# A change to a kernel

A Trainium2 kernel in Tile for eight cores. Each change is traced through the code before it is run; then its result is given, and at the end why.

## The inputs

From the reference program:

~~~python
kernel_name = 'mk_xattn_seq_d2_seqx_r8_c1c2a3'
~~~

The reference program's inputs, by name, type and shape, before any split over the cores:

~~~text
x: bfloat16 [128, 64, 160]
ctx_2048: bfloat16 [128, 64, 256]
L0_xattn_Wq: bfloat16 [160, 160]
L0_xattn_Wk: bfloat16 [160, 256]
L0_xattn_Wv: bfloat16 [160, 256]
L0_xattn_Wk_ip: bfloat16 [160, 256]
L0_xattn_Wv_ip: bfloat16 [160, 256]
L0_xattn_Wo: bfloat16 [160, 160]
L0_xattn_bo: bfloat16 [160]
L1_xattn_a1_wq: bfloat16 [160, 1280]
L1_xattn_a1_wk: bfloat16 [160, 1280]
L1_xattn_a1_wv: bfloat16 [160, 1280]
L1_xattn_a1_wo: bfloat16 [1280, 160]
L1_xattn_a1_bo: bfloat16 [160]
L1_xattn_a2_wq: bfloat16 [160, 1280]
L1_xattn_a2_wk: bfloat16 [256, 1280]
L1_xattn_a2_wv: bfloat16 [256, 1280]
L1_xattn_a2_wo: bfloat16 [1280, 160]
L1_xattn_a2_bo: bfloat16 [160]
L1_xattn_ff_w1: bfloat16 [160, 1280]
L1_xattn_ff_b1: bfloat16 [1280]
L1_xattn_ff_w2: bfloat16 [640, 160]
L1_xattn_ff_b2: bfloat16 [160]
L1_xattn_ln1_g: bfloat16 [160]
L1_xattn_ln1_b: bfloat16 [160]
L1_xattn_ln2_g: bfloat16 [160]
L1_xattn_ln2_b: bfloat16 [160]
L1_xattn_ln3_g: bfloat16 [160]
L1_xattn_ln3_b: bfloat16 [160]
~~~

## The kernel

This version passes the check below.

~~~python
import ml_dtypes
import numpy as np
from concourse import bass, mybir
BF = mybir.dt.bfloat16
F32 = mybir.dt.float32
I32 = mybir.dt.int32
AF = mybir.ActivationFunctionType
ALU = mybir.AluOpType
NT = 8
G = 2
TPG = NT // G
GT = TPG * 128
SHIFT = 28.0
VH = ((0, 8), (8, 16), (16, 20))
def input_shard_spec():
    return {
        "x": (("core_a", "core_b", "hbm"), None, None),
        "ctx_2048": (("core_a", "core_b", "hbm"), None, None),
    }
def kernel(tc, ins, outs):
    nc = tc.nc
    out = outs[0]
    W = {k.replace("L1_xattn_", ""): v for k, v in ins.items()}
    pools = [
        tc.tile_pool(name="const", bufs=1),
        tc.tile_pool(name="work", bufs=2),
        tc.tile_pool(name="pt", bufs=3),
        tc.tile_pool(name="small", bufs=4),
        tc.tile_pool(name="vp", bufs=3),
        tc.tile_pool(name="qk", bufs=5),
        tc.tile_pool(name="t2k", bufs=7),
        tc.tile_pool(name="psum", bufs=8, space=bass.MemoryType.PSUM),
    ]
    const, work, ptp, small, vp, qk, t2k, psum = [p.__enter__() for p in pools]
    load = {"act": 0.0, "dve": 0.0}
    def ps_f32():
        return psum.tile([128, 512], F32, tag="ps", name="ps")
    def ps_bf():
        return psum.tile([128, 1024], BF, tag="ps", name="ps")
    def ca(n):
        load["act"] += n * 0.833 + 60
    def cd(n, r=1.0):
        load["dve"] += n * 1.042 / r + 68
    def evac(o, i, n, bf=False):
        a = load["act"] + n * 0.833 + 60
        d = load["dve"] + n * 1.042 / (2 if bf else 1) + 68
        if a <= d:
            nc.scalar.copy(o, i)
            load["act"] = a
        else:
            nc.vector.tensor_copy(out=o, in_=i)
            load["dve"] = d
    ident_d = nc.inline_tensor(np.eye(128, dtype=ml_dtypes.bfloat16), name="ident_c")
    mk = np.zeros((128, 6), np.float32)
    for p in range(128):
        mk[p, (p % 32) // 8] = 1.0
        for v in range(2):
            mk[p, 4 + v] = float((p % 32) // 8 == 2 * ((p // 32) % 2) + v)
    mask_d = nc.inline_tensor(mk, name="mask_c")
    nc.scalar.preload_act_table_set("natural_log_exp_and_others")
    ident = const.tile([128, 128], BF, name="ident")
    mask = const.tile([128, 6], F32, name="mask")
    xf = W["x"][:].rearrange("b s c -> (b s) c").rearrange("(p t) c -> t p c", t=128)
    cf = W["ctx_2048"][:].rearrange("b s c -> (b s) c").rearrange("(p t) c -> t p c", t=128)
    w0 = {}
    cin = [t2k.tile([128, TPG, 256], BF, name="cin", tag="t2k") for g in range(G)]
    xin = [const.tile([128, TPG, 160], BF, name=f"xin{g}") for g in range(G)]
    for nm, kk in (("Wk", 256), ("Wq", 160), ("Wv", 256), ("Wo", 160)):
        w0[nm] = work.tile([128, 2, 256], BF, name="raw" + nm, tag="gt", bufs=4)
    nc.sync.dma_start(out=ident[:], in_=ident_d[:])
    nc.sync.dma_start(out=cin[0][:], in_=cf[:, 0:TPG])
    for nm in ("Wk", "Wq", "Wv", "Wo"):
        nc.scalar.dma_start(out=w0[nm][0:80, :, 0 : W["L0_xattn_" + nm].shape[1]], in_=W["L0_xattn_" + nm][:].rearrange("(k p) c -> p k c", p=80))
    nc.sync.dma_start(out=xin[0][:], in_=xf[:, 0:TPG])
    nc.sync.dma_start(out=mask[:], in_=mask_d[:])
    nc.sync.dma_start(out=cin[1][:], in_=cf[:, TPG:NT])
    nc.sync.dma_start(out=xin[1][:], in_=xf[:, TPG:NT])
    vec = const.tile([16, 256], BF, name="vec")
    nc.vector.memset(vec[:].bitcast(F32), 0.0)
    def bcast_row(nm):
        t = const.tile([128, 160], BF, name="bc_" + nm)
        nc.gpsimd.dma_start(t[:], W[nm][:].unsqueeze(0).broadcast_to([128, 160]))
        return t
    b_o0 = bcast_row("L0_xattn_bo")
    def load_w160(nm, n):
        t = const.tile([128, n], BF, name="w_" + nm)
        nc.sync.dma_start(out=t[:], in_=W[nm][0:128, :])
        if nm == "a1_wv":
            u = const.tile([128, 512], BF, name="wt_" + nm)
            for r, (h0, h1) in enumerate(VH):
                nc.sync.dma_start(out=u[32 * r : 32 * r + 32, 0 : (h1 - h0) * 64], in_=W[nm][128:160, h0 * 64 : h1 * 64])
            return t, u
        u = const.tile([128, 3, 128], BF, name="wt_" + nm)
        for r in range(4):
            nc.sync.dma_start(out=u[32 * r : 32 * r + 32, 0 : (13 - r) // 4, :],
                              in_=W[nm][128:160, :].rearrange("p (c n) -> p c n", n=128)[:, r:10:4, :])
        return t, u
    def load_w256(nm, n):
        t = const.tile([128, 2, n], BF, name="w_" + nm)
        nc.sync.dma_start(out=t[:], in_=W[nm][:].rearrange("(k p) n -> p k n", p=128))
        return t
    def load_wo(nm):
        t = const.tile([128, 10, 160], BF, name="w_" + nm)
        nc.sync.dma_start(out=t[:], in_=W[nm][:].rearrange("(k p) n -> p k n", p=128))
        return t
    for i, nm in enumerate(("ln1_g", "ln1_b", "ln2_g", "ln2_b", "ln3_g", "ln3_b")):
        nc.gpsimd.dma_start(vec[i : i + 1, 0:160], W[nm][:].unsqueeze(0))
        nc.gpsimd.dma_start(
            vec[i : i + 1, 160:256].rearrange("o (r c) -> o r c", r=3),
            W[nm][128:160].unsqueeze(0).unsqueeze(0).broadcast_to([1, 3, 32]),
        )
    nc.gpsimd.dma_start(vec[6:16, 0:128], W["ff_b1"][:].rearrange("(r c) -> r c", r=10))
    wk2 = load_w256("a2_wk", 1280)
    wv2 = load_w256("a2_wv", 1280)
    wq1 = load_w160("a1_wq", 1280)
    wk1 = load_w160("a1_wk", 1280)
    wv1 = load_w160("a1_wv", 1280)
    b_a1 = bcast_row("a1_bo")
    b_a2 = bcast_row("a2_bo")
    b_f2 = bcast_row("ff_b2")
    wo1 = load_wo("a1_wo")
    wq2 = load_w160("a2_wq", 1280)
    wo2 = load_wo("a2_wo")
    wf1 = load_w160("ff_w1", 1280)
    wf2 = const.tile([128, 5, 160], BF, name="wf2")
    nc.sync.dma_start(out=wf2[:], in_=W["ff_w2"][:].rearrange("(k p) n -> p k n", p=128))
    v0blk = const.tile([128, NT * 2, 10, 18], BF, name="v0blk")
    nc.vector.memset(v0blk[:].bitcast(F32), 0.0)
    nc.vector.memset(v0blk[0:64, :, :, 8:9], 1.0)
    nc.vector.memset(v0blk[64:128, :, :, 17:18], 1.0)
    NPT = 6
    ptb = [const.tile([128, 8, 128], BF, name=f"ptb{i}") for i in range(NPT)]
    for t in ptb:
        nc.gpsimd.memset(t[:].bitcast(F32), 0.0)
    ptn = [0]
    vcol = const.tile([128, 32], F32, name="vcol")
    def wT(nm, nk):
        t = const.tile([128, nk, 256], BF, name="T" + nm)
        raw = w0[nm]
        width = W["L0_xattn_" + nm].shape[1]
        ps = ps_bf()
        for k in range(nk):
            kw = min(128, width - 128 * k)
            for b in range(2):
                nc.tensor.transpose(ps[0:kw, k * 256 + 80 * b : k * 256 + 80 * b + 80], raw[0:80, b, 128 * k : 128 * k + kw], ident[0:80, 0:80])
        for k in range(nk):
            kw = min(128, width - 128 * k)
            if kw < 128:
                nc.vector.memset(t[:, k, :].bitcast(F32), 0.0)
            nc.vector.tensor_copy(out=t[0:kw, k, 0:160], in_=ps[0:kw, k * 256 : k * 256 + 160])
            nc.vector.tensor_copy(
                out=t[0:kw, k, 160:256].rearrange("p (r c) -> p r c", r=3),
                in_=ps[0:kw, k * 256 + 128 : k * 256 + 160].unsqueeze(1).broadcast_to([kw, 3, 32]),
            )
        return t
    xres = const.tile([128, NT, 160], F32, name="xres")
    rzall = const.tile([128, 3, NT, 20], F32, name="rzall")
    y = xin
    perm = const.tile([128, 2, 192], BF, name="perm")
    nc.gpsimd.memset(perm[:].bitcast(F32), 0.0)
    for sh in range(2):
        nc.gpsimd.tensor_copy(out=perm[:, sh, 64:128], in_=ident[:, sh:128:2])
    ctxT = [const.tile([128, 2, GT], BF, name=f"ctxT{g}") for g in range(G)]
    T0 = {}
    st = [dict() for _ in range(G)]
    def ln_a(g, li, bias, pr, newton=False):
        d = st[g]
        if pr == 0:
            d[("nh", li)] = t2k.tile([128, TPG, 256], BF, name="nh", tag="t2k")
            if li == 3:
                d["xb"] = t2k.tile([128, TPG, 256], BF, name="xb", tag="t2k")
        nh = d[("nh", li)]
        mv = small.tile([128, 2, 2], F32, name="mv")
        for k in range(2):
            sx = small.tile([128, 6], F32, name="st")
            nc.vector.bn_stats(out=sx[:], in_=xres[:, g * TPG + 2 * pr + k, :])
            nc.vector.bn_aggr(out=mv[:, k, :], in_=sx[:])
            cd(160)
            cd(10)
        rstd = small.tile([128, 2], F32, name="rstd")
        if newton:
            ve = small.tile([128, 2], F32, name="ve")
            ta = small.tile([128, 2], F32, name="ta")
            nc.vector.tensor_scalar(out=ve[:], in0=mv[:, :, 1], scalar1=1e-5, scalar2=None, op0=ALU.add)
            nc.vector.tensor_scalar(out=ta[:].bitcast(I32), in0=ve[:].bitcast(I32), scalar1=1, scalar2=None, op0=ALU.logical_shift_right)
            nc.vector.tensor_scalar(out=rstd[:].bitcast(I32), in0=ta[:].bitcast(I32), scalar1=-1, scalar2=0x5F3759DF, op0=ALU.mult, op1=ALU.add)
            for _ in range(3):
                nc.vector.tensor_tensor(out=ta[:], in0=rstd[:], in1=rstd[:], op=ALU.mult)
                nc.vector.scalar_tensor_tensor(out=ta[:], in0=ta[:], scalar=-0.5, in1=ve[:], op0=ALU.mult, op1=ALU.mult)
                nc.vector.scalar_tensor_tensor(out=rstd[:], in0=ta[:], scalar=1.5, in1=rstd[:], op0=ALU.add, op1=ALU.mult)
            cd(700)
        else:
            lnv = small.tile([128, 2], F32, name="lnv")
            nc.scalar.activation(lnv[:], mv[:, :, 1], AF.Ln, bias=1e-5)
            nc.scalar.activation(rstd[:], lnv[:], AF.Exp, scale=-0.5)
            ca(200)
        for k in range(2):
            i = 2 * pr + k
            xt = xres[:, g * TPG + i, :]
            kw = dict(scalar1=mv[:, k, 0:1], scalar2=rstd[:, k : k + 1], op0=ALU.subtract, op1=ALU.mult)
            nc.vector.tensor_scalar(out=nh[:, i, 0:128], in0=xt[:, 0:128], **kw)
            nc.vector.tensor_scalar(out=nh[:, i, 128:256].rearrange("p (r c) -> p r c", r=4),
                                    in0=xt[:, 128:160].unsqueeze(1).broadcast_to([128, 4, 32]), **kw)
            cd(250)
            cd(60)
        for k in range(2):
            p = g * TPG + 2 * pr + k
            nc.gpsimd.tensor_tensor(out=d["xb"][:, 2 * pr + k, 0:160] if li == 3 else xres[:, p, :], in0=xres[:, p, :], in1=bias[:], op=ALU.add)
    def ln_b(g, li, t0=0, t1=TPG):
        nh = st[g][("nh", li)]
        ps = [ps_bf(), ps_bf()]
        n = (t1 - t0) * 128
        for k in range(2):
            for i in range(t0, t1):
                o = (i - t0) * 128
                nc.tensor.transpose(ps[k][:, o : o + 128], nh[:, i, 128 * k : 128 * k + 128], ident[:])
        if t0 == 0:
            st[g]["nT"] = [work.tile([128, GT], BF, name=f"nT{k}", bufs=3) for k in range(2)]
        nT = st[g]["nT"]
        c = 2 * (li - 1)
        ts = slice(128 * t0, 128 * t1)
        nc.vector.tensor_scalar(out=nT[0][:, ts], in0=ps[0][:, 0:n], scalar1=vcol[:, c : c + 1], scalar2=vcol[:, c + 1 : c + 2],
                                op0=ALU.mult, op1=ALU.add)
        nc.scalar.activation(nT[1][:, ts], ps[1][:, 0:n], AF.Identity, scale=vcol[:, 16 + c : 17 + c], bias=vcol[:, 17 + c : 18 + c])
        cd(n, 2)
        ca(n + 200)
    def unit160(items):
        banks = [ps_f32() for _ in items]
        for b, (lhs, rhs, lt, rt, w) in enumerate(items):
            nc.tensor.matmul(banks[b][:, 0:w], lt, rt, start=True, stop=False)
        for b, (lhs, rhs, lt, rt, w) in enumerate(items):
            nc.tensor.matmul(banks[b][:, 0:w], lhs, rhs, start=False, stop=True)
        return banks
    def tail_item(g, wt, c, ts=slice(0, GT)):
        w, u = wt
        nT = st[g]["nT"]
        r = slice(32 * (c % 4), 32 * (c % 4) + 32)
        return (w[:, c * 128 : c * 128 + 128], nT[0][:, ts], u[r, c // 4, :], nT[1][r, ts], ts.stop - ts.start)
    def projT_unit(g, chunks):
        chunks = sorted(chunks, key=lambda z: z[2] % 4)
        banks = unit160([tail_item(g, wt, c) for _, wt, c in chunks])
        for (dst, _, c), ps in zip(chunks, banks):
            evac(dst[:, c, :], ps[:], 512)
    def projV_unit(g, V, wv, i):
        nT = st[g]["nT"]
        w, u = wv
        ts = slice(128 * i, 128 * i + 128)
        items = []
        for r, (h0, h1) in enumerate(VH):
            n = (h1 - h0) * 64
            rs = slice(32 * r, 32 * r + 32)
            items.append((nT[0][:, ts], w[:, h0 * 64 : h1 * 64], nT[1][rs, ts], u[rs, 0:n], n))
        for (h0, h1), ps in zip(VH, unit160(items)):
            evac_v(V, i, h0, h1, ps)
    def evac_v(V, i, h0, h1, ps):
        n = (h1 - h0) * 64
        evac(V[:, i, h0:h1, 0:64], ps[:, 0:n].rearrange("p (h d) -> p h d", d=64), n)
    def new_v():
        V = vp.tile([128, TPG, 20, 65], BF, name="V", tag="V")
        nc.gpsimd.memset(V[:, :, :, 64:65], 1.0)
        return V
    def new_qk():
        return qk.tile([128, 10, GT], BF, name="QK", tag="qk")
    def seg_qkv1(g):
        d = st[g]
        def first():
            d["Q"], d["K"], d["V"] = new_qk(), new_qk(), new_v()
        units = [[("Q", c) for c in range(0, 4)], [("K", c) for c in range(0, 4)], [("Q", c) for c in range(4, 8)],
                 [("K", c) for c in range(4, 8)], [("Q", 8), ("Q", 9), ("K", 8), ("K", 9)]]
        segs = []
        for u, cs in enumerate(units):
            def f(u=u, cs=cs):
                if u == 0:
                    first()
                if u == 4:
                    for n in ("Q", "K"):
                        projT_unit(g, [(d[n], wq1 if n == "Q" else wk1, c) for n2, c in cs if n2 == n])
                else:
                    projT_unit(g, [(d[n], wq1 if n == "Q" else wk1, c) for n, c in cs])
            segs.append(f)
        for i in range(TPG):
            segs.append(lambda i=i: projV_unit(g, d["V"], wv1, i))
        return segs
    def seg_q2(g):
        d = st[g]
        segs = []
        for cs in (range(0, 4), range(4, 8), range(8, 10)):
            def f(cs=cs):
                if cs[0] == 0:
                    d["Q2"] = new_qk()
                projT_unit(g, [(d["Q2"], wq2, c) for c in cs])
            segs.append(f)
        return segs
    def seg_kv2(g):
        d = st[g]
        segs = []
        for c in range(0, 10, 2):
            def f(c=c):
                if c == 0:
                    d["K2"], d["V2"] = new_qk(), new_v()
                for cc in (c, c + 1):
                    ps = ps_f32()
                    for k in range(2):
                        nc.tensor.matmul(ps[:], wk2[:, k, cc * 128 : cc * 128 + 128], ctxT[g][:, k, :], start=(k == 0), stop=(k == 1))
                    evac(d["K2"][:, cc, :], ps[:], 512)
            segs.append(f)
        for i in range(TPG):
            def f(i=i):
                for h0, h1 in VH:
                    ps = ps_f32()
                    n = (h1 - h0) * 64
                    for k in range(2):
                        nc.tensor.matmul(ps[:, 0:n], ctxT[g][:, k, 128 * i : 128 * i + 128], wv2[:, k, h0 * 64 : h1 * 64],
                                         start=(k == 0), stop=(k == 1))
                    evac_v(d["V2"], i, h0, h1, ps)
            segs.append(f)
        return segs
    def seg_attn(g, Qn, Kn, Vn, wo, li, bias, by_dma):
        d = st[g]
        pj = [(i, j) for i in range(TPG) for j in range(10)]
        loc = {}
        def S(u):
            ps = [ps_f32(), ps_f32()]
            pt = ptb[ptn[0] % NPT]
            ptn[0] += 1
            for s, (i, j) in enumerate(pj[4 * u : 4 * u + 4]):
                for hp in range(2):
                    r = slice(64 * hp, 64 * hp + 64)
                    nc.tensor.matmul(ps[hp][:, 128 * s : 128 * s + 128], d[Kn][r, j, 128 * i : 128 * i + 128],
                                     d[Qn][r, j, 128 * i : 128 * i + 128], start=True, stop=True)
                    loc[(i, 2 * j + hp)] = (pt, 4 * hp + s)
            for hp in range(2):
                v = ps[hp][:].rearrange("p (s q) -> p s q", q=128)
                for bp in range(2):
                    r = slice(64 * bp, 64 * bp + 64)
                    nc.scalar.activation(pt[r, 4 * hp : 4 * hp + 4, r], v[r, :, r], AF.Exp, bias=-SHIFT, scale=0.125)
                    ca(256)
        def PV(i):
            on = work.tile([128, 20, 64], BF, name="On")
            d[("on", i)] = on
            for h0, h1 in ((0, 7), (7, 14), (14, 20)):
                n = h1 - h0
                po = ps_f32()
                for h in range(h0, h1):
                    pt, sl = loc[(i, h)]
                    nc.tensor.matmul(po[:, (h - h0) * 65 : (h - h0) * 65 + 65], pt[:, sl, :], d[Vn][:, i, h, :], start=True, stop=True)
                pov = po[:, 0 : n * 65].rearrange("p (j d) -> p j d", d=65)
                rz = rzall[:, li - 1, g * TPG + i, h0:h1]
                nc.vector.reciprocal(out=rz, in_=pov[:, :, 64])
                nc.vector.tensor_tensor(out=on[:, h0:h1, :], in0=pov[:, :, 0:64], in1=rz.unsqueeze(2).broadcast_to([128, n, 64]), op=ALU.mult)
                cd(n * 64)
                cd(40)
        def T(i):
            on = d[("on", i)]
            OT = work.tile([128, 10, 128], BF, name="OT", bufs=3)
            d[("OT", i)] = OT
            if by_dma:
                nc.sync.dma_start_transpose(out=OT[:], in_=on[:].rearrange("p h d -> p (h d)"))
                return
            for b in range(2):
                ps = ps_bf()
                for j in range(5):
                    nc.tensor.transpose(ps[:, j * 128 : j * 128 + 128], on[:, 2 * (5 * b + j) : 2 * (5 * b + j) + 2, :].rearrange("p j d -> p (j d)"), ident[:])
                evac(OT[:, 5 * b : 5 * b + 5, :], ps[:, 0:640].rearrange("p (j q) -> p j q", q=128), 640, True)
        def WO(i):
            p = g * TPG + i
            pw = ps_f32()
            for j in range(10):
                nc.tensor.matmul(pw[:, 0:160], d[("OT", i)][:, j, :], wo[:, j, :], start=(j == 0), stop=(j == 9))
            nc.vector.tensor_tensor(out=xres[:, p, :], in0=pw[:, 0:160], in1=xres[:, p, :], op=ALU.add)
            cd(160)
            if i % 2 == 1:
                ln_a(g, li, bias, i // 2, newton=(li == 3 and g == 1))
        return [
            lambda: (S(0), S(1)), lambda: (S(2), S(3)), lambda: (PV(0), T(0) if by_dma else None),
            lambda: (S(4), S(5)), lambda: (PV(1), T(1) if by_dma else T(0)),
            lambda: (S(6), S(7)), lambda: (WO(0), PV(2), T(2) if by_dma else T(1)),
            lambda: (S(8), S(9)), lambda: (WO(1), PV(3), T(3) if by_dma else T(2)),
            lambda: (WO(2), None if by_dma else T(3)), lambda: WO(3),
        ]
    def seg_l0(g):
        d = st[g]
        p0 = g * TPG
        def a0():
            xr = t2k.tile([128, TPG, 256], BF, name="xr", tag="t2k")
            nc.vector.tensor_copy(out=xr[:, :, 0:160], in_=xin[g][:])
            for r in range(3):
                nc.vector.tensor_copy(out=xr[:, :, 160 + 32 * r : 192 + 32 * r], in_=xin[g][:, :, 128:160])
            for i in range(TPG):
                nc.gpsimd.tensor_tensor(out=xres[:, p0 + i, :], in0=xin[g][:, i, :], in1=b_o0[:], op=ALU.add)
            ps = ps_bf()
            for k in range(2):
                for i in range(TPG):
                    nc.tensor.transpose(ps[:, k * 512 + i * 128 : k * 512 + i * 128 + 128], cin[g][:, i, 128 * k : 128 * k + 128], ident[:])
            evac(ctxT[g][:], ps[:].rearrange("p (k t) -> p k t", k=2), 1024, True)
            ps = ps_bf()
            for k in range(2):
                for i in range(TPG):
                    nc.tensor.transpose(ps[:, k * 512 + i * 128 : k * 512 + i * 128 + 128], xr[:, i, 128 * k : 128 * k + 128], ident[:])
            xT = t2k.tile([128, 2, GT], BF, name="xT", tag="t2k")
            evac(xT[:], ps[:].rearrange("p (k t) -> p k t", k=2), 1024, True)
            d["xT"] = xT
        def kq(which):
            w, src = (T0["Wk"], ctxT[g]) if which == "k0" else (T0["Wq"], d["xT"])
            dst = t2k.tile([128, 2, GT], BF, name=which, tag="t2k")
            for c in range(2):
                ps = ps_f32()
                for k in range(2):
                    nc.tensor.matmul(ps[:], w[:, k, c * 128 : c * 128 + 128], src[:, k, :], start=(k == 0), stop=(k == 1))
                evac(dst[:, c, :], ps[:], 512)
            d[which] = dst
            if which == "k0":
                km = work.tile([128, 2 * TPG, 4, 64], BF, name="km", tag="km", bufs=2)
                km1 = work.tile([128, TPG, 2, 64], BF, name="km1", bufs=2)
                for v in range(4):
                    nc.vector.tensor_scalar(out=km[:, :, v, :], in0=dst[:, 0, :].rearrange("p (b k) -> p b k", k=64),
                                            scalar1=mask[:, v : v + 1], scalar2=None, op0=ALU.mult)
                    cd(200)
                for bp in range(2):
                    r = slice(64 * bp, 64 * bp + 64)
                    for v in range(2):
                        nc.vector.tensor_scalar(out=km1[r, :, v, :], in0=dst[r, 1, :].rearrange("p (i b k) -> p i b k", b=2, k=64)[:, :, bp, :],
                                                scalar1=mask[r, 4 + v : 5 + v], scalar2=None, op0=ALU.mult)
                        cd(100)
                d["km"], d["km1"] = km, km1
        def v0():
            for bb in range(2):
                ps = ps_f32()
                for b4 in range(4):
                    b = 4 * bb + b4
                    for hp in range(2):
                        for k in range(2):
                            nc.tensor.matmul(ps[64 * hp : 64 * hp + 64, b4 * 80 : b4 * 80 + 80],
                                             ctxT[g][:, k, b * 64 : b * 64 + 64],
                                             T0["Wv"][:, k, 0:160].rearrange("p (j h d) -> p h j d", h=2, d=8)[:, hp],
                                             start=(k == 0), stop=(k == 1))
                for hp in range(2):
                    evac(v0blk[64 * hp : 64 * hp + 64, g * 2 * TPG + 4 * bb : g * 2 * TPG + 4 * bb + 4, :, 9 * hp : 9 * hp + 8].rearrange("p b j d -> p (b j) d"),
                         ps[64 * hp : 64 * hp + 64, 0:320].rearrange("p (bj d) -> p bj d", d=8), 320)
        def s0(i, half):
            km, km1, q0 = d["km"], d["km1"], d["q0"]
            pts = d.setdefault(("pts", i), {})
            ps = [ps_f32(), ps_f32()]
            pt = ptp.tile([128, 2, 320], BF, name="pt")
            for s in range(5):
                for bk in range(2):
                    rg = 2 * half + bk
                    r = slice(32 * rg, 32 * rg + 32)
                    if s < 4:
                        bp, v = s // 2, s % 2
                        jj, c = 2 * rg + v, 0
                        lt = km[r, 2 * i + bp, 2 * v : 2 * v + 2, :]
                    else:
                        bp, jj, c = half, 8 + bk, 1
                        lt = km1[r, i, :, :]
                    t0 = i * 128 + bp * 64
                    nc.tensor.matmul(ps[bk][:, s * 64 : s * 64 + 64], lt.rearrange("p v k -> p (v k)"), q0[r, c, t0 : t0 + 64], start=True, stop=True)
                    pts[(bp, jj)] = pt[:, bk, s * 64 : s * 64 + 64]
            for bk in range(2):
                nc.scalar.activation(pt[:, bk, :], ps[bk][:, 0:320], AF.Exp, scale=float(1.0 / np.sqrt(8.0)))
                ca(320)
        def pv0(i0):
            if i0 == 0:
                d["on0"] = t2k.tile([128, TPG, 256], BF, name="on0", tag="t2k")
                nc.gpsimd.memset(d["on0"][:, :, 160:256], 0.0)
            for i in (i0, i0 + 1):
                po = ps_f32()
                for (bp, jj), sl in sorted(d[("pts", i)].items(), key=lambda z: (z[0][1], z[0][0])):
                    nc.tensor.matmul(po[64 * bp : 64 * bp + 64, jj * 18 : jj * 18 + 18],
                                     sl, v0blk[:, 2 * (p0 + i) + bp, jj, :], start=True, stop=True)
                pov = po[:, 0:180].rearrange("p (h d) -> p h d", d=9)
                rz = rzall[:, 0, p0 + i, :]
                nc.vector.reciprocal(out=rz, in_=pov[:, :, 8])
                cd(120)
                nc.vector.tensor_tensor(out=d["on0"][:, i, 0:160].rearrange("p (h d) -> p h d", d=8), in0=pov[:, :, 0:8],
                                        in1=rz.unsqueeze(2).broadcast_to([128, 20, 8]), op=ALU.mult)
                cd(160)
        def t0():
            on = d["on0"]
            ps = ps_bf()
            for k in range(2):
                for i in range(TPG):
                    nc.tensor.transpose(ps[:, k * 512 + i * 128 : k * 512 + i * 128 + 128], on[:, i, 128 * k : 128 * k + 128], ident[:])
            oT = t2k.tile([128, 2, GT], BF, name="oT", tag="t2k")
            evac(oT[:], ps[:].rearrange("p (k t) -> p k t", k=2), 1024, True)
            d["oT"] = oT
        def wo0():
            for pr in range(2):
                pw = ps_f32()
                for i in range(2):
                    t = 2 * pr + i
                    for k in range(2):
                        nc.tensor.matmul(pw[:, i * 160 : i * 160 + 160], d["oT"][:, k, t * 128 : t * 128 + 128],
                                         T0["Wo"][:, k, 0:160], start=(k == 0), stop=(k == 1))
                nc.vector.tensor_tensor(out=xres[:, p0 + 2 * pr : p0 + 2 * pr + 2, :], in0=pw[:, 0:320].rearrange("p (i c) -> p i c", c=160),
                                        in1=xres[:, p0 + 2 * pr : p0 + 2 * pr + 2, :], op=ALU.add)
                cd(320)
            for pr in range(2):
                ln_a(g, 1, b_a1, pr)
        segs = [a0, lambda: kq("k0"), lambda: kq("q0"), v0]
        for i in range(TPG):
            for half in range(2):
                segs.append(lambda i=i, half=half: s0(i, half))
                if i == 2 and half == 0:
                    segs.append(lambda: pv0(0))
        segs += [lambda: pv0(2), t0, wo0]
        return segs
    def seg_ff(g, t0, t1):
        d = st[g]
        ts = slice(128 * t0, 128 * t1)
        n = 128 * (t1 - t0)
        def f1(cs):
            order = sorted([(c + 5, 0) for c in cs] + [(c, 1) for c in cs], key=lambda z: z[0] % 4)
            banks = dict(zip(order, unit160([tail_item(g, wf1, c, ts) for c, _ in order])))
            for c in cs:
                gt = work.tile([128, GT], BF, name="gt", bufs=4)
                nc.scalar.activation(gt[:, 0:n], banks[(c + 5, 0)][:, 0:n], AF.Gelu, bias=vcol[:, 11 + c : 12 + c])
                ca(n + 140)
                nc.vector.scalar_tensor_tensor(out=d["aT"][:, c, ts], in0=banks[(c, 1)][:, 0:n], scalar=vcol[:, 6 + c : 7 + c], in1=gt[:, 0:n],
                                               op0=ALU.add, op1=ALU.mult)
                cd(n + 60)
        def f2(pr):
            pw = ps_f32()
            p = g * TPG + 2 * pr
            for sh in range(2):
                o = pw[:, sh * 160 : sh * 160 + 160]
                for t in range(2):
                    nc.tensor.matmul(o, perm[:, sh, 64 - 64 * t : 192 - 64 * t], d["xb"][:, 2 * pr + t, 0:160], start=(t == 0), stop=False)
                for c in range(5):
                    nc.tensor.matmul(o, d["aT"][:, c, 256 * pr + sh : 256 * pr + 256 : 2], wf2[:, c, :], start=False, stop=(c == 4))
            evac(y[g][:, 2 * pr : 2 * pr + 2, :], pw[:, 0:320].rearrange("p (i c) -> p i c", c=160), 320)
            cd(320)
            send(g, pr)
        def first():
            if t0 == 0:
                d["aT"] = work.tile([128, 5, GT], BF, name="aT", tag="km", bufs=2)
            f1((0, 2))
        return [first, lambda: f1((1, 3)), lambda: f1((4,))] + [lambda pr=pr: f2(pr) for pr in range(t0 // 2, t1 // 2)]
    def mix(a, b):
        out = []
        run([lambda f=f: out.append(f) for f in a], [lambda f=f: out.append(f) for f in b])
        return out
    def run(a, b=()):
        a, b = list(a), list(b)
        n, m = len(a), len(b)
        ib = 0
        for k, f in enumerate(a):
            f()
            while ib < m and (ib + 1) * n <= (k + 1) * m:
                b[ib]()
                ib += 1
        for f in b[ib:]:
            f()
    of = out[:].rearrange("b s c -> (b s) c").rearrange("(r q p s) c -> p q r (s c)", r=8, q=4, s=2)
    cc = None
    ev = {}
    def send(g, pr):
        k = 2 * g + pr
        cc.remote_dma_broadcast_einops(ev[k][:], y[g][:, 2 * pr : 2 * pr + 2, :].rearrange("p a b -> p (a b)"), remote_sem=cc.sems[k],
                                       repeat="R p f -> S p R f")
    def store(k):
        cc.wait_inc(cc.sems[k], 16, acquire=[ev[k][:]])
        for h in range(2):
            nc.sync.dma_start(out=of[:, k, 4 * h : 4 * h + 4], in_=ev[k][:, 4 * h : 4 * h + 4])
    with tc.manual_schedule(engines={mybir.EngineType.PE}):
        for nm in ("Wk", "Wq", "Wv", "Wo"):
            T0[nm] = wT(nm, 2)
        la, lb = seg_l0(0), seg_l0(1)
        k2a, k2b = seg_kv2(0), seg_kv2(1)
        qa, qb = seg_qkv1(0), seg_qkv1(1)
        run(la[0:4])
        run(la[4:], mix(lb[0:7], k2a[0:5]))
        pv = ps_bf()
        nc.tensor.transpose(pv[:, 0:16], vec[:, 0:128], ident[0:16, 0:16])
        nc.tensor.transpose(pv[:, 16:32], vec[:, 128:256], ident[0:16, 0:16])
        nc.vector.tensor_copy(out=vcol[:], in_=pv[:, 0:32])
        run(lb[7:10], k2a[5:9])
        ln_b(0, 1)
        run(lb[10:], qa[0:5])
        a1a, a1b = [seg_attn(g, "Q", "K", "V", wo1, 2, b_a2, True) for g in range(G)]
        run(qa[5:])
        run(a1a[0:2])
        ln_b(1, 1)
        run(a1a[2:9], qb)
        run([a1b[0], a1b[1], a1a[9], a1b[2], a1b[3], a1a[10]], k2b[0:2])
        run(a1b[4:9], [k2b[2], lambda: ln_b(0, 2)] + seg_q2(0))
        a2a, a2b = [seg_attn(g, "Q2", "K2", "V2", wo2, 3, b_f2, g == 0) for g in range(G)]
        run([a2a[0], a2a[1], k2b[3], a1b[9], a2a[2], a2a[3], a1b[10]], k2b[4:6])
        run(a2a[4:9], k2b[6:9] + [lambda: ln_b(1, 2)])
        et = [qk.tile([128, 2, 8, 320], BF, name="ev", tag="qk") for g in range(G)]
        for k in range(4):
            ev[k] = et[k // 2][:, k % 2]
        with tc.collective(replica_groups=[list(range(8))], shared_outs=[e[:] for e in et], sems=4) as cc:
            fa, fb0, fb1 = seg_ff(0, 0, 4), seg_ff(1, 0, 2), seg_ff(1, 2, 4)
            with tc.manual_schedule(engines={mybir.EngineType.PE, mybir.EngineType.Activation}):
                q2b = seg_q2(1)
                run([q2b[0], q2b[1], a2a[9], a2b[0], q2b[2], a2b[1], a2a[10], a2b[2], a2b[3], a2b[4], a2b[5]])
                ln_b(0, 3)
                run([a2b[7], a2b[6], fa[0], a2b[8]])
                run(fa[1:])
                store(0)
                store(1)
                ln_b(1, 3, 0, 2)
                run([a2b[9], fb0[0], a2b[10]])
                run(fb0[1:])
                ln_b(1, 3, 2, 4)
                store(2)
                run(fb1)
                store(3)
    for p in reversed(pools):
        p.__exit__(None, None, None)
~~~

## The check

Each version is built for the chip and then run in the instruction-level simulator with its race detector on. The run must end, and the outputs must be finite and agree with the reference within bounds. A version can fail by a data race, a semaphore race, a deadlock, NaN or inf, wrong values, a read of memory that it has not written, or a refusal by the build. The simulator fills memory that was never written with NaN and refuses most reads of bytes that still belong to an earlier tile. Tile gives a tile its slot at its first write; tiles of one tag take their slots in the order in which the code first writes them, while other ready work may be reordered; a deadlock over slots is found when the kernel is built.

## Change 1, to the kernel above

~~~diff
--- before.py
+++ after.py
@@ -562,7 +562,7 @@
         cc.wait_inc(cc.sems[k], 16, acquire=[ev[k][:]])
         for h in range(2):
             nc.sync.dma_start(out=of[:, k, 4 * h : 4 * h + 4], in_=ev[k][:, 4 * h : 4 * h + 4])
-    with tc.manual_schedule(engines={mybir.EngineType.PE}):
+    with tc.manual_schedule(engines={mybir.EngineType.PE, mybir.EngineType.Activation, mybir.EngineType.DVE}):
         for nm in ("Wk", "Wq", "Wv", "Wo"):
             T0[nm] = wT(nm, 2)
         la, lb = seg_l0(0), seg_l0(1)
~~~

### Trace

1. The diff has one hunk. The outer `tc.manual_schedule(engines={mybir.EngineType.PE})` gains `Activation` and `DVE`. No buffer, bank, semaphore, tag, shape or index is altered. What changes is that ACT and DVE instructions of the outer block now keep the order of the code, as PE already did. The inner block (`PE`, `Activation`) is untouched.

2. Question: can the fixed order meet a tag with too few slots? For `qk` (5), the sixth tile, K2 of group 1, comes after `a1a[7]`, where the last S of group 0 has read Q and K. For `vp` (3), V2 of group 1 follows `a1a[8]`, the last PV of group 0. `OT` (3) has at most two or three live, because each WO precedes the next T. These close in code order.

3. The tag `pt` in `ptp` has `bufs=3`. Each `s0` makes one `pt`, first written by ACT's Exp. It is freed only by the PV matmuls in `pv0`. `pv0(0)` stands after `s0(2,0)`, so five tiles are written in code order before the first reader. The fourth Exp must therefore wait for PV of i=0, which PE issues later. ACT is now in order, so everything behind that Exp on ACT waits too. Question: can PE reach that PV with 8 PSUM banks while ACT stands still? Only DVE evacuations free banks, so the choices of `evac` must be computed.

4. Interleaving: `la[4:]` has 12 entries and the mix has 12: lb0, lb1, kv0, lb2, kv1, lb3, lb4, kv2, lb5, kv3, lb6, kv4. Costs (ACT/DVE): f32 512 is 486.5/601.5; 320 is 326.6/401.4; 256 is 273.2/334.8; bf16 1024 is 913/601.5. After `la[0:4]`, act=3352 and dve=3399.

5. First stall, group 0 `s0(1,1)`: before it act reaches 6771 and dve 6998; its two Exps bring act to 7424. lb2 (`q0`) goes DVE (7599 against 7911), then ACT (7911). `s0(2,0)` brings act to 8564. kv1 goes DVE, DVE (8802). Held banks: 2 + 1 + 2 = 5, and `po` fits. PV of i=0 frees two `pt` slots, so this stall closes.

6. Second stall, `s0(3,0)`: `pt` of `s0(2,0)`, `s0(2,1)` and group 1 `s0(0,0)` fill the three slots. act=11829, dve=9658. kv2 goes DVE twice. Held: 2 + 2 + 2 banks, then `po` is the seventh. This closes as well.

7. Then kv3 goes DVE twice (12919), `t0` goes DVE (13521), lb6 brings act to 13789. `wo0` adds 803 to dve and the two `ln_a` calls add 3089 to dve and 453 to act: dve=17412, act=14242. kv4 goes ACT twice: act=15215.

8. Third stall: `run(lb[7:10], k2a[5:9])` gives `s0(1,1)`, kv5, `s0(2,0)`, kv6, `pv0(0)`, all group 1 on the `lb` side. Group 1's `s0(0,0)`, `s0(0,1)` and `s0(1,0)` already hold all three `pt` slots, read only by `pv0(0)`. The Exp of `s0(1,1)` blocks ACT at act=15868.

9. Banks from there. `s0(1,1)` holds 2. kv5 makes three V chunks (512, 512, 256): 16354 against 18014, 16841 against 18014, 17114 against 17747, so all three go to `nc.scalar.copy`, behind the blocked Exp: 5 held. `s0(2,0)` holds 2 more: 7, act=17767. kv6's first chunk takes the eighth; 18254 against 18014 sends it to DVE, which frees it. The second chunk takes it again; 18254 against 18615 sends it to ACT. Eight are held. The third chunk's matmul finds no bank.

10. The circle: PE waits for a bank; the banks wait for ACT copies and Exps; ACT waits for a `pt` slot; the slot waits for PV in `pv0(0)`, after kv6 in PE order. DVE has no evacuation left to free a bank. With ACT unfixed, the kv5 copies can pass the blocked Exp, which frees three banks and explains why the earlier version gets through. The PSUM capacity of 8 banks of 2 KiB is what the Trainium skill's PSUM page gives, and each `ps` tile fills one.

11. Remaining places: the nested inner block comes after this point, so it does not matter first. Data dependencies remain tracked, so no race or wrong value precedes the circle. Forecast: the scheduler should find the slot deadlock over `pt` and `ps` at build, on every order that keeps ACT and PE in code order.

Verdict before the run: it deadlocks (chance of passing: 4 in 100).

### Result

The version deadlocked.

~~~text
concourse.bass_interp.DeadlockException: Deadlock detected!
Tile V_1777 (needed by I-1778, InstMemset from kernel.py::260) is waiting for a slot of tag 'V' (without tag= or offset=, a tile's tag is its name) of pool 'vp' (bufs=3); all of that tag's slots are held by V_1003, V_1356, V_466.
Tile pt_833 (needed by I-844, InstActivation from kernel.py::460) is waiting for a slot of tag 'pt' (without tag= or offset=, a tile's tag is its name) of pool 'pt' (bufs=3); all of that tag's slots are held by pt_626, pt_679, pt_759.
Tile ps_881 (needed by I-882, InstMatmult from kernel.py::313) is waiting for a slot of tag 'ps' (without tag= or offset=, a tile's tag is its name) of pool 'psum' (bufs=8); all of that tag's slots are held by ps_831, ps_832, ps_846, ps_850, ps_854, ps_858, ps_859, ps_877.
If the tiles on a line above must be live at the same time, raise bufs= for their tag or give some of them another tag.
Core 0, ins I-845, InstActivation from kernel.py::460 deadlocked waiting for instruction I-844, InstActivation from kernel.py::460 to start in instruction I-845
Core 0, ins I-849, InstTensorCopy from kernel.py::48 deadlocked waiting for instruction I-845, InstActivation from kernel.py::460 to start in instruction I-849
Core 0, ins I-853, InstTensorCopy from kernel.py::48 deadlocked waiting for instruction I-849, InstTensorCopy from kernel.py::48 to start in instruction I-853
Core 0, ins I-857, InstTensorCopy from kernel.py::48 deadlocked waiting for instruction I-853, InstTensorCopy from kernel.py::48 to start in instruction I-857
Core 0, ins I-871, InstActivation from kernel.py::460 deadlocked waiting for instruction I-844, InstActivation from kernel.py::460 to start in instruction I-871
Core 0, ins I-871, InstActivation from kernel.py::460 deadlocked waiting for instruction I-857, InstTensorCopy from kernel.py::48 to start in instruction I-871
[cut]
~~~

## Trying a fix

Steps 8 to 10 found this fault. `pt_833` (I-844) is the fourth `pt` of group 1, behind `pt_626`, `pt_679`, `pt_759`. `ps_881` is kv6's third chunk; `ps_846`, `ps_850`, `ps_854` are kv5's banks. Code order needs six `pt` slots, paid for from `t2k`.

~~~diff
--- before.py
+++ after.py
@@ -25,9 +25,9 @@
         tc.tile_pool(name="const", bufs=1),
         tc.tile_pool(name="work", bufs=2),
-        tc.tile_pool(name="pt", bufs=3),
+        tc.tile_pool(name="pt", bufs=6),
         tc.tile_pool(name="small", bufs=4),
         tc.tile_pool(name="vp", bufs=3),
         tc.tile_pool(name="qk", bufs=5),
-        tc.tile_pool(name="t2k", bufs=7),
+        tc.tile_pool(name="t2k", bufs=5),
         tc.tile_pool(name="psum", bufs=8, space=bass.MemoryType.PSUM),
     ]
~~~

The most `pt` tiles live in code order is six: four of group 0 and two of group 1 before `pv0(2)`. Six slots remove each wait of an Exp on a later PV. Space grows by 3 * 1280 = 3840 bytes per partition and shrinks by 2 * 2048 = 4096. At most four `t2k` tiles are live in code order, so five suffice. A miscounted tag elsewhere is the remaining risk; the other tags recount within their slots. Chance of passing: 90 in 100.

The patched version passed the check.

The run confirms that the patch cures the fault with the added order kept. It gives up two `t2k` slots of lookahead; the patched version was not run on a chip. The `t2k` cut was not tested alone.

"Code order needs six `pt` slots" is too strong: six are live at the peak, but steps 5 and 6 show waits over three slots that close. Three slots deadlocked in change 1; four and five were not run.

## Why change 1 failed

When all slots of its tag are held, a tile waits for one until an earlier tile's last use is over. On an engine held to code order, everything behind that tile's first write waits too. That a slot is taken at the first write comes from the check's description, and that such a write waits, with what stands behind it, from the slot lines and the wait chains in the message.

In the kernel before the change ACT was unordered here, so the copies of kv5 could overtake the Exp and free their banks.

On a chip. The build stops while the instructions are being ordered, so no program exists and nothing reaches a chip.

The trace in hindsight. The forecast was right, by the real cause. Steps 8 and 9 decided it: the three `pt` holders, and the bank count of 2, 5, 7, 8. The message agrees that kv6's first bank was released, its second held and its third refused.

Step 2 is false in one reason: "each WO precedes the next T". On the `by_dma` path of `seg_attn`, `T(0)` and `T(1)` both stand before `WO(0)`; two live tiles still fit `bufs=3`, so nothing turned on it.

The result settles the third stall of step 8. The patched version passed with ACT and DVE still ordered, so the order alone is not a fault once the slots suffice. Whether ACT order without DVE deadlocks with three slots was not run.

To carry over. When an engine is added to `manual_schedule`, simulate each small-`bufs` tag its instructions write: if the last reader that must free a slot comes later on another ordered engine, count the PSUM banks whose evacuations queue behind the blocked write.
